# Modulated transformer block with causal attention and mixture-of-experts feed-forward layer

A Trainium2 kernel in raw Bass, and a series of changes to it. Each change is traced through the code, then its result is given.

The kernel normalises and modulates `B` = 4 batches of 256 tokens, runs causal attention over `G` = 4 groups of `GH` = 4 heads, and then a feed-forward layer with `NSH` = 2 shared and `E` = 8 routed experts. Each token takes its two best experts: the pool engine scatters its row into `slots_x`, the engines work through `STEPS` = 15 steps of `SW` = 256 rows, and the pool engine gathers the results from `slots_y`. The sync engine issues most of the plain loads and stores; the tensor engine multiplies pairs of high and low float32 parts into the eight banks of `ps`, which the scalar and vector engines read out. Every engine runs its own stream, and only counted semaphores order one against another. Many buffers are reused in rings of two to four, or share bytes with buffers of an earlier phase.

## The inputs

The reference program's inputs, by name, type and shape:

~~~text
L0_attn_x: float32 [4, 256, 256]
L0_attn_Wq: float32 [256, 256]
L0_attn_bq: float32 [256]
L0_attn_Wk: float32 [256, 256]
L0_attn_bk: float32 [256]
L0_attn_Wv: float32 [256, 256]
L0_attn_bv: float32 [256]
L0_attn_Wo: float32 [256, 256]
L0_attn_bo: float32 [256]
L0_ffn_w_router: float32 [8, 256]
L0_ffn_wg: float32 [8, 640, 256]
L0_ffn_wu: float32 [8, 640, 256]
L0_ffn_wd: float32 [8, 256, 640]
L0_ffn_sg: float32 [2, 640, 256]
L0_ffn_su: float32 [2, 640, 256]
L0_ffn_sd: float32 [2, 256, 640]
L0_c: float32 [4, 256]
L0_wmod: float32 [256, 1536]
~~~

## The kernel

This version passes the check below. Parts that the changes do not touch are left out, as marked.

~~~python
import concourse.bass as bass
from concourse import mybir
from contextlib import ExitStack
B, N, C = 4, 256, 256
H, D = 16, 16
P = 128
T = B * N
NT = T // P
TB = N // P
KC = C // P
GH = 4
G = H // GH
E, NSH, I = 8, 2, 640
IT = I // P
TC = 512
NCH = T // TC
SCALE = float(D) ** -0.5
NEG_INF = -1.0e9
EPS = 1e-5
SA, CA, GA, SB, CB, GB = range(6)
WC = 2 * KC * P + C
TOPK = 2
SW = 2 * P
STEPS = TOPK * T // SW + E - 1
LATE_FROM = 3
SHARED_AT = (E - 1, E - 3)
UN = 2 * B
HD = D + 1
VS = (H - 1) * HD + P
STR = P // GH
FLOOR = -3.0e38
EXP_MAX = 87.0
def adaln_block_kernel(nc, x, c_t, wmod, wqk, bqk, low_rows, wv, bv, wo, bo, wr, experts, shared, out):
# ... lines 34 to 37 left out
    ALU = mybir.AluOpType
    ACT = mybir.ActivationFunctionType
    AX = mybir.AxisListType
# ... lines 41 to 44 left out
    with ctx:
        def sb(name, shape, dt=fp32, where=ctx):
            return where.enter_context(nc.sbuf_tensor(name, shape, dt))
        def sem(name):
            return ctx.enter_context(nc.semaphore(name))
# ... lines 50 to 67 left out
        xt_hi, xt_lo = ([sb("xt_" + part, [P, KC, SW], f32r, where=a5)] for part in ("hi", "lo"))
        a5.close()
        lg_t = sb("lg_t", [E, T])
        rt = {n: sb("r_" + n, [P, NT, E]) for n in ("z", "e", "p", "s", "eq1", "t1", "m1", "s2", "eq2", "t2", "m2", "slot", "u1", "u2")}
        rv = {n: sb("r_" + n, [P, NT]) for n in ("v1", "i1", "v2", "i2", "den", "rden", "c1", "c2", "f1", "f2")}
        chosen = sb("chosen", [P, NT, E], bf16)
        rank = sb("rank", [P, NT + 1, E])
        over = sb("over", [P, E, T // SW])
        blocks = sb("blocks", [P, E])
        ahead = sb("ahead", [P, E, E])
        first_block = sb("first_block", [P, E])
        end_block = sb("end_block", [P, E])
        past = sb("past", [1, STEPS, E])
        step_e = sb("step_e", [1, STEPS])
        step_c = sb("step_c", [1, STEPS])
        step_i = sb("step_i", [1, STEPS], i32)
        slot_i = [sb(f"slot_i{j}", [P, NT], i32) for j in range(TOPK)]
        a6 = ExitStack()
        r_f = sb("r_f", [P, 2, SW], where=a6)
        r_hi = sb("r_hi", [P, IT, SW], f32r, where=a6)
        r_lo = sb("r_lo", [P, IT, SW], f32r, where=a6)
        a6.close()
        act_f = sb("act_f", [P, 2, TC])
        act_hi = sb("act_hi", [P, 2, TC], f32r)
        act_lo = sb("act_lo", [P, 2, TC], f32r)
        a3 = ExitStack()
        y_out = sb("y_out", [P, TB, C], where=a3)
        y_shared = sb("y_shared", [P, NT, C], where=a3)
        xt_hi.append(sb("xt_hi_odd", [P, KC, SW], f32r, where=a3))
        xt_lo.append(sb("xt_lo_odd", [P, KC, SW], f32r, where=a3))
        a3.close()
# ... lines 99 to 113 left out
        SR, TR = 4, 2
# ... lines 115 to 168 left out
        ps = ctx.enter_context(nc.psum_tensor("ps", [P, 8, 512], fp32))
# ... lines 170 to 276 left out
        UE = NCH * IT
        QB = (0, 2 * P)
        slots_x = nc.dram_tensor("slots_x", (STEPS * SW, C), fp32).ap()
        slots_y = nc.dram_tensor("slots_y", (STEPS * SW, C), fp32).ap()
        rows_dram = nc.dram_tensor("rows_dram", (B, 4, C), fp32).ap()
        block = ctx.enter_context(nc.Block())
        def load_expert(sp, e):
            sp.dma_start(w_raw[:, e, :, :], experts[e].rearrange("p (i w) -> p i w", w=WC)).then_inc(s_we[e], 16)
        def load_shared(sp, j):
            sp.dma_start(w_raw[:, SHARED_AT[j], :, :], shared[j].rearrange("p (i w) -> p i w", w=WC)).then_inc(s_ws[j], 16)
        def step_of(dram, k):
            return dram[ds(k * SW, SW), :].rearrange("(t p) c -> p t c", p=P)
        @block.sync
        def _(sp):
            def load_x(b):
                sp.dma_start(x_sb[:, TB * b:TB * b + TB, :], x_tiles[:, TB * b:TB * b + TB, :]).then_inc(s_xload[b], 16)
            sp.sem_inc(s_yst, 16)
            load_x(0)
# ... lines 295 to 301 left out
            sp.wait_ge(s_kdz, 2)
            def k_to_strips(g):
                for ch in range(NCH):
                    sp.wait_ge(s_k, g * NCH + ch + 1)
                    for r in range(GH):
                        rows_r, tok = slice(STR * r, STR * r + STR), slice(ch * TC, (ch + 1) * TC)
                        sp.dma_start(kd[rows_r, :, r, tok].bitcast(fp32), k_parts[rows_r, :, tok].bitcast(fp32)).then_inc(s_kd[ch], 16)
            slots_by_row = slots_x.rearrange("(p r) c -> p r c", p=P)
            third = STEPS * SW // P // (G - 1)
            sp.wait_ge(s_zeros, 1)
            with sp.Fori(0, G - 1) as g:
                k_to_strips(g)
                sp.dma_start(slots_by_row[:, ds(g * third, third), :],
                             zeros[:, :].unsqueeze(1).to_broadcast([P, third, C])).then_inc(s_zero, 16)
            k_to_strips(G - 1)
            sp.wait_ge(s_at, 1 + G * UN)
            sp.wait_ge(s_zero, 16 * (G - 1))
            sp.wait_ge(s_wos, 2)
            load_shared(sp, 0)
            for e in range(LATE_FROM):
                load_expert(sp, e)
            sp.wait_ge(s_h2l, B)
            sp.wait_ge(s_h2h, B)
            sp.wait_ge(s_htok, NT)
            load_shared(sp, 1)
            for e in range(LATE_FROM, E - 3):
                load_expert(sp, e)
            for j in range(NSH):
                sp.wait_ge(s_wh, (j + 1) * IT)
                sp.wait_ge(s_wlo, (j + 1) * IT)
                load_expert(sp, SHARED_AT[j])
            sp.wait_ge(s_scat, 16 * TOPK * NT)
            load_expert(sp, E - 2)
            sp.dma_start(xg[:, :, :], step_of(slots_x, 0)).then_inc(s_xg, 16)
            sp.wait_ge(s_gt, 1)
            sp.dma_start(xg[:, :, :], step_of(slots_x, 1)).then_inc(s_xg, 16)
            def store_step(k):
                sp.wait_ge(s_yo, k + 3)
                sp.sem_inc(s_own, 1)
                sp.dma_start(step_of(slots_y, k), y_out[:, :, :]).then_inc(s_yst, 16)
            with sp.Fori(0, STEPS - 2) as k:
                sp.wait_ge(s_gt, k + 2)
                sp.sem_inc(s_own, 1)
                sp.dma_start(xg[:, :, :], step_of(slots_x, k + 2)).then_inc(s_xg, 16)
                store_step(k)
            for k in range(STEPS - 2, STEPS):
                store_step(k)
            for n in range(NT):
                sp.wait_ge(s_res, n + 1)
                sp.dma_start(out_tiles[:, n, :], x_sb[:, n, :]).then_inc(s_out, 16)
            sp.wait_ge(s_out, 16 * NT)
        def inverse_deviation(pool, k):
            t = slice(TB * (k % B), TB * (k % B) + TB)
            pool.wait_ge(s_mv, TB * (k + 1))
            pool.tensor_scalar(var_eps[:, t], mv[:, t, 1], EPS, None, ALU.add).then_inc(s_pstep, 1)
            pool.wait_ge(s_pstep, 4 + k if k < B else 7 + k)
            pool.tensor_tensor(rstd[:, t], var_eps[:, t], half[:, :], ALU.pow).then_inc(s_rstd, 1)
        @block.gpsimd
        def _(pool):
            pool.memset(ident[:, :], 0.0).then_inc(s_pstep, 1)
            pool.memset(mask[:, :], 0.0).then_inc(s_pstep, 1)
            pool.memset(half[:, :], -0.5).then_inc(s_pstep, 1)
            pool.memset(zeros[:, :], 0.0).then_inc(s_zeros, 1)
            pool.wait_ge(s_pstep, 3)
            pool.affine_select(out=ident[:, :], in_=ident[:, :], compare_op=ALU.not_equal, fill=1.0,
                               base=0, pattern=[[-1, P]], channel_multiplier=1).then_inc(s_ident, 1)
# ... lines 368 to 379 left out
            pool.memset(ones[:, :], 1.0).then_inc(s_const, 1)
            pool.wait_ge(s_wrs, 1)
            pool.tensor_tensor(wr_lo[:, :, :], wr_sb[:, :, :], wr_hi[:, :, :].bitcast(fp32), ALU.subtract).then_inc(s_wrs, 1)
            pool.wait_ge(s_wos, 1)
            pool.tensor_tensor(wo_lo[:, :, :], wo_raw[:, :, :], wo_hi[:, :, :].bitcast(fp32), ALU.subtract).then_inc(s_wos, 1)
            pool.iota(cand[:, :, :], pattern=[[0, NT], [1, E]], base=-E, channel_multiplier=0,
                      allow_small_or_imprecise_dtypes=True).then_inc(s_const, 1)
# ... lines 387 to 395 left out
            pool.affine_select(out=upper[:, :], in_=upper[:, :], compare_op=ALU.is_ge, fill=0.0,
                               base=-1, pattern=[[1, P]], channel_multiplier=-1).then_inc(s_const, 1)
            pool.wait_ge(s_gstep, 7)
            pool.dma_start(rows_dram, rows_fin[:, :, :]).then_inc(s_rows, 16)
            pool.wait_ge(s_rows, 16)
# ... lines 401 to 403 left out
            pool.wait_ge(s_small, 16 * 5)
            pool.tensor_tensor(y_gated.rearrange("p a t c -> p (a t) c"), ga_b[:, :, :],
                               bo_b[:, :].unsqueeze(1).to_broadcast([P, B, C]), ALU.mult).then_inc(s_xb, 1)
            pool.wait_ge(s_xb, 1)
            pool.wait_ge(s_xn, NT)
            for b in range(B):
                pool.tensor_tensor(x_sb[:, TB * b:TB * b + TB, :], x_sb[:, TB * b:TB * b + TB, :],
                                   y_gated.rearrange("p a t c -> p (a t) c")[:, b:b + 1, :].to_broadcast([P, TB, C]),
                                   ALU.add).then_inc(s_xb, 1)
            for b in range(B):
                inverse_deviation(pool, B + b)
            for i in range(IT):
                pool.wait_ge(s_wh, i + 1)
                pool.tensor_tensor(w_lo[:, i, :], w_raw[:, SHARED_AT[0], i, :], w_hi[:, i, :].bitcast(fp32),
                                   ALU.subtract).then_inc(s_wlo, 1)
            pool.wait_ge(s_zero, 16 * (G - 1))
            pool.wait_ge(s_slot, TOPK)
            pool.wait_ge(s_htok, NT)
            for n in range(NT):
                for j in range(TOPK):
                    pool.indirect_dma_start(slots_x[:, :], bass.IndirectOffsetOnAxis(ap=slot_i[j][:, n:n + 1], axis=0),
                                            h_tok[:, n, :], None).then_inc(s_scat, 16)
            pool.wait_ge(s_sh, 2)
            for n in range(NT):
                pool.tensor_tensor(y_shared[:, n, :], y_shared[:, n, :], gb_b[:, n // TB, :], ALU.mult).then_inc(s_shg, 1)
            for n in range(NT):
                pool.wait_ge(s_shg, n + 1)
                pool.tensor_tensor(x_sb[:, n, :], x_sb[:, n, :], y_shared[:, n, :], ALU.add).then_inc(s_x3, 1)
            pool.wait_ge(s_yst, 16 * (STEPS + 1))
            for n in range(NT):
                for j in range(TOPK):
                    pool.indirect_dma_start(y_in[:, n, j, :], None, slots_y[:, :],
                                            bass.IndirectOffsetOnAxis(ap=slot_i[j][:, n:n + 1], axis=0)).then_inc(s_yin[n], 16)
        def ln_stats(dve, k):
            for t in range(TB):
                n = TB * (k % B) + t
                dve.bn_stats(stats[:, n, :], x_sb[:, n, :]).then_inc(s_st, 1)
            for t in range(TB):
                n = TB * (k % B) + t
                dve.wait_ge(s_st, TB * k + t + 1)
                dve.bn_aggr(mv[:, n, :], stats[:, n, :]).then_inc(s_mv, 1)
        def ln_norm(dve, k):
            dve.wait_ge(s_rstd, k + 1)
            for t in range(TB):
                n = TB * (k % B) + t
                dve.tensor_scalar(xn[:, n, :], x_sb[:, n, :], mv[:, n, 0:1], rstd[:, n:n + 1],
                                  ALU.subtract, ALU.mult).then_inc(s_xn, 1)
        def ln_transpose(pe, k):
            pe.wait_ge(s_xn, TB * (k + 1))
# ... lines 453 to 459 left out
        def ln_high(act, k):
            b = k % B
            act.wait_ge(s_hful, KC * (k + 1))
            act.activation(h_hi[:, :, b * N:(b + 1) * N], h_full[:, k % 2, :, :], ACT.Copy).then_inc(s_hhi, 1)
        def ln_full(dve, k):
# ... lines 465 to 468 left out
            for c in range(KC):
                dve.tensor_scalar(h_full[:, k % 2, c, :], ps[:, 6 + k % 2, c * N:(c + 1) * N],
                                  mod_sb[:, 1, c, b:b + 1], mod_sb[:, 0, c, b:b + 1],
                                  ALU.mult, ALU.add).then_inc(s_hful, 1)
        def ln_low(dve, k):
            b = k % B
            dve.wait_ge(s_hhi, k + 1)
            dve.tensor_tensor(h_lo[:, :, b * N:(b + 1) * N], h_full[:, k % 2, :, :],
                              h_hi[:, :, b * N:(b + 1) * N].bitcast(fp32), ALU.subtract).then_inc(s_hlo, 1)
        def products(pe, dst, pairs, start=True, stop=True, skip=False):
            for j, (a, m) in enumerate(pairs):
                last = pe.matmul(dst, a, m, start=start and j == 0, stop=stop and j == len(pairs) - 1,
                                 skip_group_check=skip)
            return last
        def three(a_hi, a_lo, m_hi, m_lo):
            return [(a_hi, m_hi), (a_hi, m_lo), (a_lo, m_hi)]
        LG_AT, RK_AT = 3, 7
        def attention_to_channels(pe, b):
            if b >= 2:
                pe.wait_ge(s_otl, b - 1)
            for t in range(TB):
                for c in range(KC):
                    last = pe.transpose(ps[:, 4 + b % 2, t * C + c * P:t * C + (c + 1) * P],
                                        attn[:, TB * b + t, c * P:(c + 1) * P], ident[:, :])
            last.then_inc(s_ot, 1)
        def project_out(pe, b):
            pe.wait_ge(s_otl, b + 1)
            if b >= 2:
                pe.wait_ge(s_yg, b - 1)
            for t in range(TB):
                pairs = []
                for k in range(KC):
                    c = slice(t * C + k * P, t * C + (k + 1) * P)
                    pairs += three(ot_hi[:, b % 2, c], ot_lo[:, b % 2, c], wo_hi[:, k, :], wo_lo[:, k, :])
                last = products(pe, ps[:, 6 + b % 2, t * C:(t + 1) * C], pairs)
            last.then_inc(s_y, 1)
        def tokens_to_channels(pe, b):
            pe.wait_ge(s_htok, TB * (b + 1))
            for c in range(KC):
                for t in range(TB):
                    last = pe.transpose(ps[:, b, c * N + t * P:c * N + (t + 1) * P],
                                        h_tok[:, TB * b + t, c * P:(c + 1) * P], ident[:, :])
            last.then_inc(s_h2t, 1)
        def channels_high(act, b):
            act.wait_ge(s_h2t, b + 1)
            act.activation(h_hi[:, :, b * N:(b + 1) * N], ps[:, b, :].rearrange("p (c n) -> p c n", c=KC),
                           ACT.Copy).then_inc(s_h2h, 1)
        def channels_low(dve, b):
            dve.wait_ge(s_h2h, b + 1)
            dve.tensor_tensor(h_lo[:, :, b * N:(b + 1) * N], ps[:, b, :].rearrange("p (c n) -> p c n", c=KC),
                              h_hi[:, :, b * N:(b + 1) * N].bitcast(fp32), ALU.subtract).then_inc(s_h2l, 1)
        LEAD = 3
        def split_tile(u):
            e, i = divmod(u - (IT + 2), UE)
            return (e + 1, i) if e >= 0 and i < (IT if e == 0 else 2) else None
        def next_weights(e, eid, i):
            if e == 1:
                return w_raw[:, SHARED_AT[1], i, :]
            return w_raw[:, ds(eid, 1), i, :].rearrange("p a w -> p (a w)")
        PROJ_K, PROJ_Q = {1: 0, 5: 1}, {2: 0, 6: 1}
        PROJ_BANK = 7
        FIRST_BANKS = ((5, 4), (7, 6))
        @block.tensor
        def _(pe):
# ... lines 533 to 542 left out
            for b in range(B):
                ln_transpose(pe, b)
            def rows_by_batch():
                pe.wait_ge(s_wmod[1], 16)
                pe.wait_ge(s_mod, 2)
                for i, m in enumerate((GA, GB, SB, CB)):
                    last = products(pe, ps[0:B, i // 2, (i % 2) * C:(i % 2 + 1) * C],
                                    [(sc_sb[:, k, :], wmod_sb[:, k, m * C:(m + 1) * C]) for k in range(KC)])
                last.then_inc(s_modp, 1)
            def value_products(b):
                pe.wait_ge(s_hlo, b + 1)
                if b >= 2:
                    pe.wait_ge(s_v, b - 1)
                for t in range(TB):
                    tok = slice((TB * b + t) * P, (TB * b + t + 1) * P)
                    pairs = []
                    for k in range(KC):
                        pairs += three(h_hi[:, k, tok], h_lo[:, k, tok], wv_hi[:, k, :], wv_lo[:, k, :])
                    last = products(pe, ps[:, 2 + b % 2, t * C:(t + 1) * C], pairs)
                last.then_inc(s_vp, 1)
            def project(m, g, ch, bank, done):
                tok = slice(ch * TC, (ch + 1) * TC)
                pairs = []
                for k in range(KC):
                    w = slice((m * KC + k) * P, (m * KC + k + 1) * P)
                    pairs += three(wqk_hi[:, w], wqk_lo[:, w], h_hi[:, k, tok], h_lo[:, k, tok])
                products(pe, ps[:, bank, :], pairs).then_inc(done, 1)
            def project_k(g, ch, bank):
                pe.wait_ge(s_wqks, g + 1)
                pe.wait_ge(s_q, g * NCH + ch)
                project(1, g, ch, bank, s_projk)
            def project_q(g, ch, bank):
                pe.wait_ge(s_k, g * NCH + ch + 1)
                project(0, g, ch, bank, s_projq)
            def scores(g, u):
                b, pair = u // 2, u % 2
                if u % (UN // NCH) == 0:
                    ch = u // (UN // NCH)
                    pe.wait_ge(s_q, g * NCH + ch + 1)
                    pe.wait_ge(s_kd[ch], (g + 1) * GH * 16)
                if not (isinstance(g, int) and g * UN + u < 2):
                    pe.wait_ge(s_ttr, g * UN + u - 1)
                for qt in range(TB):
                    q = q_st[:, b * N + qt * P:b * N + (qt + 1) * P]
                    keys = (qt + 1) * P
                    last = products(pe, ps[:, 2 * pair + qt, 0:2 * keys],
                                    [(q, kd[:, part, 2 * pair:2 * pair + 2, b * N:b * N + keys]) for part in range(2)])
                last.then_inc(s_s, 1)
            def transposes(g, u):
                pe.wait_ge(s_exp, g * UN + u + 1)
                if not (isinstance(g, int) and g * UN + u == 0):
                    pe.wait_ge(s_pta, g * UN + u)
                    pe.wait_ge(s_ptv, g * UN + u)
                for j in range(6):
                    last = pe.transpose(ps[:, 4 + j // 3, (j % 3) * P:(j % 3 + 1) * P],
                                        p_sb[:, u % SR, j * P:(j + 1) * P], ident[:, :])
                last.then_inc(s_t, 1)
# ... lines 600 to 613 left out
            def group(g, last=False):
                for u in range(UN):
                    over, ahead = divmod(u + 3, UN)
                    if not (last and over):
                        scores(g + over, ahead)
                    over, ahead = divmod(u + 1, UN)
                    if not (last and over):
                        transposes(g + over, ahead)
                    values(g, u)
                    if u in PROJ_K and not last:
                        project_k(g + 1, PROJ_K[u], PROJ_BANK)
                    if u in PROJ_Q and not last:
                        project_q(g + 1, PROJ_Q[u], PROJ_BANK)
            pe.wait_ge(s_wqks, 1)
            for ch in range(NCH):
                pe.wait_ge(s_hlo, (ch + 1) * TC // N)
                project(1, 0, ch, FIRST_BANKS[ch][0], s_projk)
                project(0, 0, ch, FIRST_BANKS[ch][1], s_projq)
                if ch == 0:
                    pe.wait_ge(s_wvs, 2)
                for b in range(ch * TC // N, (ch + 1) * TC // N):
                    value_products(b)
            rows_by_batch()
            pe.wait_ge(s_gstep, 3)
            for u in range(3):
                scores(0, u)
                if u == 0:
                    pe.wait_ge(s_v, B)
            transposes(0, 0)
            with pe.Fori(0, G - 1) as g:
                group(g)
            group(G - 1, last=True)
            pe.wait_ge(s_at, 1 + G * UN)
            pe.wait_ge(s_wos, 2)
            for b in range(B):
                attention_to_channels(pe, b)
                if b >= 1:
                    project_out(pe, b - 1)
            project_out(pe, B - 1)
            for b in range(B):
                tokens_to_channels(pe, b)
            pe.wait_ge(s_wrs, 2)
            for ch in range(NCH):
                pe.wait_ge(s_h2l, (ch + 1) * TC // N)
                tok = slice(ch * TC, (ch + 1) * TC)
                pairs = []
                for k in range(KC):
                    pairs += three(wr_hi[:, k, :], wr_lo[:, k, :], h_hi[:, k, tok], h_lo[:, k, tok])
                last = products(pe, ps[:, 4 + ch, :], pairs)
            last.then_inc(s_lg, 1)
            def gate_up(u):
                ch, i = u // IT % NCH, u % IT
                if u % UE < IT:
                    pe.wait_ge(s_wlo, u // UE * IT + i + 1)
                if u >= 2:
                    pe.wait_ge(s_au, u - 1)
                tok = slice(ch * TC, (ch + 1) * TC)
                for part in range(2):
                    pairs = []
                    for k in range(KC):
                        c = slice((part * KC + k) * P, (part * KC + k + 1) * P)
                        pairs += three(w_hi[:, i, c], w_lo[:, i, c], h_hi[:, k, tok], h_lo[:, k, tok])
                    last = products(pe, ps[:, 2 * part + u % 2, :], pairs)
                last.then_inc(s_gu, 1)
            def down(u):
                if u == 0:
                    pe.wait_ge(s_lgt, 1)
                ch, i = u // IT % NCH, u % IT
                pe.wait_ge(s_al, u + 1)
                for t in range(TC // P):
                    n = ch * (TC // P) + t
                    a = slice(t * P, (t + 1) * P)
# ... lines 686 to 698 left out
            for u in range(NSH * UE):
# ... lines 700 to 714 left out
                if u >= 2 and u in (LG_AT, RK_AT):
                    down(u - 2)
                    pe.wait_ge(s_rz if u == LG_AT else s_rkc, 1)
                gate_up(u)
                if u >= 1 and u + 1 not in (LG_AT, RK_AT):
# ... lines 720 to 763 left out
        def _(act):
# ... lines 765 to 782 left out
            def group_weights_high(g):
                act.wait_ge(s_projq, g * NCH)
                act.sem_inc(s_own, 1)
                act.activation(wqk_hi[:, :], wqk_raw[:, ds(g, 1), :].rearrange("p a w -> p (a w)"),
                               ACT.Copy).then_inc(s_wqkh, 1)
            def k_high(g, ch, bank, first=False):
                tok = slice(ch * TC, (ch + 1) * TC)
                act.wait_ge(s_projk, g * NCH + ch + 1)
                if not first:
                    act.wait_ge(s_kd[ch], g * GH * 16)
                act.sem_inc(s_own, 1)
                act.activation(k_parts[:, 0, tok], ps[:, bank, :], ACT.Identity, bias=bqk_sb[:, 2, ds(g, 1)]).then_inc(s_khi, 1)
            def q_high(g, ch, bank, first=False):
                tok = slice(ch * TC, (ch + 1) * TC)
                act.wait_ge(s_projq, g * NCH + ch + 1)
                if not first:
                    act.wait_ge(s_q, g * NCH + ch + 1 - NCH)
                act.sem_inc(s_own, 1)
                act.activation(q_sub[:, tok], ps[:, bank, :], ACT.Identity,
# ... lines 802 to 811 left out
            def weights_out(g, u):
                act.wait_ge(s_t, g * UN + u + 1)
                act.activation(p_t[:, u % TR, 0:3 * P], ps[:, 4, 0:3 * P], ACT.Copy).then_inc(s_pta, 1)
            def group(g, last=False):
                for u in range(UN):
                    if not last:
                        if u == 0:
                            group_weights_high(g + 1)
                        if u - 1 in PROJ_K:
                            k_high(g + 1, PROJ_K[u - 1], PROJ_BANK)
                        if u - 1 in PROJ_Q:
                            q_high(g + 1, PROJ_Q[u - 1], PROJ_BANK)
                    over, ahead = divmod(u + 2, UN)
                    if not (last and over):
                        exps(g + over, ahead)
                    over, ahead = divmod(u + 1, UN)
                    if not (last and over):
                        weights_out(g + over, ahead)
            act.wait_ge(s_small, 16 * 5)
            for ch in range(NCH):
                k_high(0, ch, FIRST_BANKS[ch][0], first=True)
                q_high(0, ch, FIRST_BANKS[ch][1], first=True)
            act.activation(wr_hi[:, :, :], wr_sb[:, :, :], ACT.Copy).then_inc(s_wrs, 1)
            act.wait_ge(s_wol, 16)
            act.activation(wo_hi[:, :, :], wo_raw[:, :, :], ACT.Copy).then_inc(s_wos, 1)
            act.wait_ge(s_wqkl[1], 16)
            act.wait_ge(s_wrs, 2)
            exps(0, 0)
            weights_out(0, 0)
# ... lines 841 to 849 left out
            def shared_high(i):
                act.activation(w_hi[:, i, :], w_raw[:, SHARED_AT[0], i, :], ACT.Copy).then_inc(s_wh, 1)
# ... lines 852 to 855 left out
            for i in range(B, IT):
                shared_high(i)
            act.wait_ge(s_lg, 1)
            act.activation(lg_t[:, :], ps[0:E, 4:6, :].rearrange("p a w -> p (a w)"), ACT.Copy).then_inc(s_lgt, 1)
            for u in range(NSH * UE):
# ... lines 861 to 895 left out
            def step_hidden(k, odd, first=False, last=False):
                for i in range(IT):
                    ring = (odd + i) % 2
                    act.wait_ge(s_rgu, k * IT + i + 1)
                    act.activation(r_f[:, ring, :], ps[:, i, 0:SW], ACT.Silu).then_inc(s_rsilu, 1)
                    if i < LEAD or not last:
                        step_k, tile = (k, i + IT - LEAD) if i < LEAD else (k + 1, i - LEAD)
                        if i in (0, LEAD):
                            eid = act.value_load(step_i[0:1, ds(step_k, 1)], min_val=0, max_val=E - 1)
                        act.activation(w_hi[:, tile, :], next_weights(2, eid, tile), ACT.Copy).then_inc(s_wh, 1)
                    act.wait_ge(s_rau, k * IT + i + 1)
                    act.activation(r_hi[:, i, :], r_f[:, ring, :], ACT.Copy).then_inc(s_rah, 1)
                    if i == 2 and not last:
                        step_tokens_high(k + 1, 1 - odd, 7)
                    if i == 3 and not first:
                        step_out(k - 1, 1 - odd)
# ... lines 912 to 922 left out
        def _(dve):
            dve.sem_inc(s_at, 1)
            steps = {}
            def step(ins, s):
                steps[s.name] = steps.get(s.name, 0) + 1
                ins.then_inc(s, 1)
                dve.wait_ge(s, steps[s.name])
# ... lines 930 to 942 left out
            def gates():
                dve.wait_ge(s_gstep, 3)
                dve.scalar_tensor_tensor(out=gate_abs[:, :, :], in0=rows[:, 0:2, :], scalar=-1.0, in1=rows[:, 0:2, :],
                                         op0=ALU.mult, op1=ALU.max).then_inc(s_gstep, 1)
                dve.tensor_scalar(gate_sign[:, :, :], rows[:, 0:2, :], 0.0, 2.0, ALU.is_ge, ALU.mult).then_inc(s_gstep, 1)
                dve.wait_ge(s_gstep, 5)
                dve.tensor_scalar(gate_sign[:, :, :], gate_sign[:, :, :], 1.0, None, ALU.subtract).then_inc(s_gstep, 1)
                dve.wait_ge(s_gstep, 6)
                dve.scalar_tensor_tensor(out=rows_fin[:, 0:2, :], in0=gate_abs[:, :, :], scalar=0.25, in1=gate_sign[:, :, :],
                                         op0=ALU.max, op1=ALU.mult).then_inc(s_gstep, 1)
                dve.wait_ge(s_gstep, 7)
            for b in range(B):
                dve.wait_ge(s_xload[b], 16)
# ... lines 956 to 978 left out
            def k_low(g, ch, bank):
                tok = slice(ch * TC, (ch + 1) * TC)
                dve.wait_ge(s_khi, g * NCH + ch + 1)
                dve.scalar_tensor_tensor(out=k_parts[:, 1, tok], in0=ps[:, bank, :], scalar=bqk_sb[:, 2, ds(g, 1)],
                                         in1=k_parts[:, 0, tok].bitcast(fp32), op0=ALU.add, op1=ALU.subtract).then_inc(s_k, 1)
            def q_strips(g, ch, bank):
                tok = slice(ch * TC, (ch + 1) * TC)
                dve.wait_ge(s_qsub, g * NCH + ch + 1)
                dve.scalar_tensor_tensor(out=q_st[:, tok], in0=ps[:, bank, :], scalar=bqk_sb[:, 0, ds(g, 1)],
                                         in1=q_sub[:, tok].bitcast(fp32), op0=ALU.add, op1=ALU.subtract).then_inc(s_q, 1)
            def masked(g, u):
                pair = u % 2
# ... lines 991 to 1001 left out
                dve.wait_ge(s_ttr, g * UN + u + 1)
                dve.tensor_scalar(nmax[:, u % SR, :], rmax[:, u % SR, :], -SCALE, None, ALU.mult).then_inc(s_nm, 1)
            def weights_out(g, u):
                dve.wait_ge(s_t, g * UN + u + 1)
                dve.tensor_copy(p_t[:, u % TR, 3 * P:6 * P], ps[:, 5, 0:3 * P]).then_inc(s_ptv, 1)
# ... lines 1007 to 1018 left out
            def group(g, last=False):
                for u in range(UN):
                    over, ahead = divmod(u + 3, UN)
                    if not (last and over):
                        masked(g + over, ahead)
                    if not last:
                        if u == 0:
                            group_weights_low(g + 1)
                        if u - 1 in PROJ_K:
                            k_low(g + 1, PROJ_K[u - 1], PROJ_BANK)
                        if u - 1 in PROJ_Q:
                            q_strips(g + 1, PROJ_Q[u - 1], PROJ_BANK)
                    over, ahead = divmod(u + 1, UN)
                    if not (last and over):
                        weights_out(g + over, ahead)
                    normalise(g, u)
# ... lines 1035 to 1053 left out
            gates()
            dve.wait_ge(s_wrs, 2)
            weights_out(0, 0)
            with dve.Fori(0, G - 1) as g:
# ... lines 1058 to 1063 left out
            def gated(b):
# ... lines 1065 to 1067 left out
                dve.tensor_tensor(y_gated[:, b % 2, :, :], ps[:, 6 + b % 2, :].rearrange("p (t c) -> p t c", c=C),
                                  ga_b[:, b:b + 1, :].to_broadcast([P, TB, C]), ALU.mult).then_inc(s_yg, 1)
            def residual(b):
                dve.wait_ge(s_yg, b + 1)
                tiles = slice(TB * b, TB * b + TB)
                dve.tensor_tensor(x_sb[:, tiles, :], x_sb[:, tiles, :], y_gated[:, b % 2, :, :], ALU.add).then_inc(s_x2, 1)
                dve.wait_ge(s_x2, b + 1)
                ln_stats(dve, B + b)
            def modulated(b):
                dve.wait_ge(s_mv, TB * (B + b + 1))
                for t in range(TB):
                    n = TB * b + t
                    dve.scalar_tensor_tensor(out=h_mean[:, b % 2, t, :], in0=x_sb[:, n, :], scalar=mv[:, n, 0:1],
                                             in1=cb_b[:, b, :], op0=ALU.subtract, op1=ALU.mult).then_inc(s_hstep, 1)
                dve.wait_ge(s_rstd, B + b + 1)
                for t in range(TB):
                    n = TB * b + t
                    dve.wait_ge(s_hstep, n + 1)
                    dve.scalar_tensor_tensor(out=h_tok[:, n, :], in0=h_mean[:, b % 2, t, :], scalar=rstd[:, n:n + 1],
                                             in1=sb_b[:, b, :], op0=ALU.mult, op1=ALU.add).then_inc(s_htok, 1)
            attention_low(0)
            attention_low(1)
# ... lines 1090 to 1102 left out
            R = s_rstep
# ... lines 1104 to 1114 left out
            def second():
                step(dve.scalar_tensor_tensor(out=rt["s2"][:, :, :], in0=rt["m1"][:, :, :], scalar=-2.0,
                                              in1=rt["s"][:, :, :], op0=ALU.mult, op1=ALU.add), R)
                largest(rt["s2"], "2")
                dve.tensor_tensor(chosen[:, :, :], rt["m1"][:, :, :], rt["m2"][:, :, :], ALU.add).then_inc(s_rk_in, 1)
            def weights():
                step(dve.tensor_tensor(rv["den"][:, :], rv["v1"][:, :], rv["v2"][:, :], ALU.add), R)
# ... lines 1122 to 1124 left out
            def slots():
# ... lines 1126 to 1130 left out
                                       ALU.mult), R)
                step(dve.tensor_reduce(first_block[:, :], ahead[:, :, :], AX.X, ALU.add), R)
                step(dve.scalar_tensor_tensor(out=rt["slot"][:, :, :], in0=first_block[:, :].unsqueeze(1).to_broadcast([P, NT, E]),
                                              scalar=float(SW), in1=rank[:, 0:NT, :],
                                              op0=ALU.mult, op1=ALU.add), R)
                for j in ("1", "2"):
                    step(dve.tensor_tensor(rt["u" + j][:, :, :], rt["m" + j][:, :, :], rt["slot"][:, :, :], ALU.mult), R)
                    step(dve.tensor_reduce(rv["f" + j][:, :], rt["u" + j][:, :, :], AX.X, ALU.add), R)
                    dve.tensor_copy(slot_i[int(j) - 1][:, :], rv["f" + j][:, :]).then_inc(s_slot, 1)
            def step_experts():
                step(dve.tensor_tensor(end_block[:, :], first_block[:, :], blocks[:, :], ALU.add), R)
                step(dve.tensor_tensor(past[:, :, :], end_block[0:1, :].unsqueeze(1).to_broadcast([1, STEPS, E]),
                                       step_no[:, :, :], ALU.is_le), R)
                step(dve.tensor_reduce(step_e[:, :], past[:, :, :], AX.X, ALU.add), R)
                step(dve.tensor_scalar(step_c[:, :], step_e[:, :], E - 1.0, None, ALU.min), R)
                dve.tensor_copy(step_i[:, :], step_c[:, :]).then_inc(s_steps, 1)
            dve.wait_ge(s_const, 10)
            for u in range(NSH * UE):
                if u == LG_AT:
                    dve.wait_ge(s_lgs, 1)
                    dve.tensor_scalar(rt["z"][:, :, :], ps[:, u % 2, 0:NT * E].rearrange("p (n e) -> p n e", e=E),
                                      -1.0, EXP_MAX, ALU.mult, ALU.min).then_inc(s_rz, 1)
                if u == RK_AT:
                    dve.wait_ge(s_rk, 1)
                    step(dve.tensor_copy(rank[:, :, :], ps[:, u % 2, 0:(NT + 1) * E].rearrange("p (n e) -> p n e", e=E)), s_rkc)
                dve.wait_ge(s_silu, u + 1)
                dve.tensor_tensor(act_f[:, u % 2, :], act_f[:, u % 2, :], ps[:, 2 + u % 2, :], ALU.mult).then_inc(s_au, 1)
                if u >= 1 and split_tile(u - 1):
                    e, i = split_tile(u - 1)
                    eid = None
                    if e == 2:
                        dve.wait_ge(s_steps, 1)
                        eid = dve.value_load(step_i[0:1, 0:1], min_val=0, max_val=E - 1)
                    dve.wait_ge(s_wh, e * IT + i + 1)
# ... lines 1165 to 1188 left out
            def step_hidden(k, odd, last=False):
                for i in range(IT):
                    ring = (odd + i) % 2
                    dve.wait_ge(s_rsilu, k * IT + i + 1)
                    dve.tensor_tensor(r_f[:, ring, :], r_f[:, ring, :], ps[:, i, SW:2 * SW], ALU.mult).then_inc(s_rau, 1)
                    if i < LEAD or not last:
                        step_k, tile = (k, i + IT - LEAD) if i < LEAD else (k + 1, i - LEAD)
                        if i in (0, LEAD):
                            eid = dve.value_load(step_i[0:1, ds(step_k, 1)], min_val=0, max_val=E - 1)
                        dve.wait_ge(s_wh, (step_k + NSH) * IT + tile + 1)
                        dve.tensor_tensor(w_lo[:, tile, :], next_weights(2, eid, tile), w_hi[:, tile, :].bitcast(fp32),
                                          ALU.subtract).then_inc(s_wlo, 1)
                    dve.wait_ge(s_rah, k * IT + i + 1)
                    dve.tensor_tensor(r_lo[:, i, :], r_f[:, ring, :], r_hi[:, i, :].bitcast(fp32),
                                      ALU.subtract).then_inc(s_ral, 1)
                    if i == 2 and not last:
                        step_tokens_low(k + 1, 1 - odd, 7)
            with dve.Fori(0, STEPS // 2) as pair:
                for odd in range(2):
                    step_hidden(pair * 2 + odd, odd)
            step_hidden(STEPS - 1, 0, last=True)
            dve.wait_ge(s_x3, NT)
            for n in range(NT):
                dve.wait_ge(s_c1, n + 1)
                dve.scalar_tensor_tensor(out=mix[:, n, :], in0=y_in[:, n, 1, :], scalar=rv["c2"][:, n:n + 1],
                                         in1=y_in[:, n, 0, :], op0=ALU.mult, op1=ALU.add).then_inc(s_c2, 1)
                dve.wait_ge(s_c2, n + 1)
                dve.tensor_tensor(mix[:, n, :], mix[:, n, :], gb_b[:, n // TB, :], ALU.mult).then_inc(s_c3, 1)
                dve.wait_ge(s_c3, n + 1)
                dve.tensor_tensor(x_sb[:, n, :], x_sb[:, n, :], mix[:, n, :], ALU.add).then_inc(s_res, 1)
def kernel(**inputs):
    import numpy as np
    import concourse.bacc as bacc
    from concourse.bass_utils import run_bass_kernel_spmd as run
    a = {k.removeprefix("L0_"): np.asarray(v) for k, v in inputs.items()}
    def by_rows(w):
        return w.reshape(-1, P, w.shape[1]).transpose(1, 0, 2)
    def strips(w):
        w = w.reshape(G, GH, 1, D, *w.shape[1:])
        return np.concatenate([w, w], axis=2).reshape(G, GH * 2 * D, *w.shape[4:])
    wq, wk = (strips(a["attn_W" + n]) for n in "qk")
    wqk = np.stack([wq, wk], 1).reshape(G, 2, P, KC, P).transpose(4, 0, 1, 3, 2)
    bq, bk = (strips(a["attn_b" + n].reshape(H * D)) for n in "qk")
    low = np.tile(np.repeat(np.array([0.0, 1.0], np.float32), D), GH)
    bq_low = np.where(low[None] > 0, bq, np.zeros_like(bq))
    arrays = {
        "x": a["attn_x"].reshape(T, C),
        "c_t": a["c"].T.reshape(KC, P, B).transpose(1, 0, 2),
        "wmod": by_rows(a["wmod"]),
        "wqk": wqk.reshape(P, G, 2 * KC * P),
        "bqk": np.stack([bq.T, bq_low.T, bk.T], 1),
        "low_rows": low[:, None],
        "wv": by_rows(a["attn_Wv"].T),
        "bv": a["attn_bv"],
        "wo": by_rows(a["attn_Wo"].T),
        "bo": a["attn_bo"],
        "wr": by_rows(np.concatenate([a["ffn_w_router"].T, np.zeros((C, P - E), a["ffn_w_router"].dtype)], 1)),
    }
    def expert(g, u, d):
        g, u = (by_rows(m.T).reshape(P, KC, IT, P).transpose(0, 2, 1, 3).reshape(P, IT, KC * P) for m in (g, u))
        return np.concatenate([g, u, by_rows(d.T)], 2).reshape(P, IT * WC)
    arrays["experts"] = np.stack([expert(a["ffn_wg"][e], a["ffn_wu"][e], a["ffn_wd"][e]) for e in range(E)])
    arrays["shared"] = np.stack([expert(a["ffn_sg"][j], a["ffn_su"][j], a["ffn_sd"][j]) for j in range(NSH)])
    nc = bacc.Bacc("TRN2", target_bir_lowering=False, num_devices=1)
    arrays = {f"in_{k}": np.ascontiguousarray(v) for k, v in arrays.items()}
    args = [nc.dram_tensor(k, v.shape, mybir.dt.from_np(v.dtype), kind="ExternalInput").ap() for k, v in arrays.items()]
    out = nc.dram_tensor("out_x", (T, C), mybir.dt.float32, kind="ExternalOutput").ap()
    adaln_block_kernel(nc, *args, out)
    r = run(nc, [arrays], core_ids=[0])
    return r.results[0]["out_x"].reshape(B, N, C)
~~~

## The check

Each version is built for the chip and then run in the instruction-level simulator with its race detector on. The run must end, and the outputs must be finite and agree with the reference within bounds. A version can fail by a data race (a PSUM bank conflict among them), a semaphore race, a deadlock, NaN or inf, wrong values, a read of memory that it has not written, or a refusal by the build. The simulator fills memory that was never written with NaN and refuses most reads of bytes that still belong to an earlier tile.

## Change 1, to the kernel above

~~~diff
--- before.py
+++ after.py
@@ -416,7 +416,7 @@
                 pool.wait_ge(s_wh, i + 1)
                 pool.tensor_tensor(w_lo[:, i, :], w_raw[:, SHARED_AT[0], i, :], w_hi[:, i, :].bitcast(fp32),
                                    ALU.subtract).then_inc(s_wlo, 1)
-            pool.wait_ge(s_zero, 16 * (G - 1))
+            pool.wait_ge(s_zero, 16 * G)
             pool.wait_ge(s_slot, TOPK)
             pool.wait_ge(s_htok, NT)
             for n in range(NT):
~~~

The pool engine's wait on `s_zero` before it scatters token rows into `slots_x` is raised from `16 * (G - 1)` to `16 * G`. Two things are to be checked: whether every zeroing of `slots_x` has landed before the first scatter, and whether the increments that the sync engine's DMAs give `s_zero` add up to the value the pool engine now waits for.

Every zeroing of `slots_x` is a DMA in the sync engine's loop `with sp.Fori(0, G - 1) as g:`. With `G` = 4 the loop makes 3 trips. `third` is 15 * 256 / 128 / 3 = 10 rows per partition, so three trips cover all 30 rows. Each ends in `.then_inc(s_zero, 16)`, and the `k_to_strips(G - 1)` after the loop comes without a zeroing. A count of 48 therefore means that all of `slots_x` is zeroed, and a wait for 48 or more orders the scatters after it.

The increments add up to 3 * 16 = 48, which is what the sync engine's own `sp.wait_ge(s_zero, 16 * (G - 1))` asks for. The pool engine now asks for 64 and stops in front of its scatters, so `s_scat` stays at 0.

The sync engine comes to `sp.wait_ge(s_scat, 16 * TOPK * NT)`, needs 256 and stops too. The first load of `xg` stands behind that line, so no expert step can start. The sync engine's zeroings are all spent, so the missing 16 never come and the run cannot end.

Verdict: it deadlocks.

Result: the version deadlocked.

~~~text
DeadlockException: Deadlock detected!
simulate(): machine quiescent with 42 timeline(s) still parked — deadlock:
  core 0 I-123: parked on SemWait { wait: SyncWait { sync_type: semaphore, id: 199, ant_name: Some("s_scat"), wait_mode: sem_ge_imm, wait_value: Some(256), wait_reg: None }, receive_overhead_ns: 0 }
  core 0 I-1786: parked on DeviceAcquire { device: Engine { engine: PE, component: WAIT_STAGE }, role: OTHER, parts: DeviceParts { mask: 65535, mode: 0 } }
  core 0 I-1786: parked on SemWait { wait: SyncWait { sync_type: semaphore, id: 193, ant_name: Some("s_al"), wait_mode: sem_ge_imm, wait_value: Some(18), wait_reg: None }, receive_overhead_ns: 29 }
  core 0 I-1787: parked on DeviceAcquire { device: Engine { engine: PE, component: WAIT_STAGE }, role: OTHER, parts: DeviceParts { mask: 65535, mode: 0 } }
[cut]
~~~

## Change 2, to the kernel above

~~~diff
--- before.py
+++ after.py
@@ -1208,14 +1208,21 @@
                     step_hidden(pair * 2 + odd, odd)
             step_hidden(STEPS - 1, 0, last=True)
             dve.wait_ge(s_x3, NT)
-            for n in range(NT):
-                dve.wait_ge(s_c1, n + 1)
-                dve.scalar_tensor_tensor(out=mix[:, n, :], in0=y_in[:, n, 1, :], scalar=rv["c2"][:, n:n + 1],
-                                         in1=y_in[:, n, 0, :], op0=ALU.mult, op1=ALU.add).then_inc(s_c2, 1)
-                dve.wait_ge(s_c2, n + 1)
-                dve.tensor_tensor(mix[:, n, :], mix[:, n, :], gb_b[:, n // TB, :], ALU.mult).then_inc(s_c3, 1)
-                dve.wait_ge(s_c3, n + 1)
-                dve.tensor_tensor(x_sb[:, n, :], x_sb[:, n, :], mix[:, n, :], ALU.add).then_inc(s_res, 1)
+            for k in range(B + 2):
+                if k < B:
+                    for n in range(TB * k, TB * k + TB):
+                        dve.wait_ge(s_c1, n + 1)
+                        dve.scalar_tensor_tensor(out=mix[:, n, :], in0=y_in[:, n, 1, :], scalar=rv["c2"][:, n:n + 1],
+                                                 in1=y_in[:, n, 0, :], op0=ALU.mult, op1=ALU.add).then_inc(s_c2, 1)
+                if 0 <= k - 1 < B:
+                    tiles = slice(TB * (k - 1), TB * k)
+                    dve.wait_ge(s_c2, TB * k)
+                    dve.tensor_tensor(mix[:, tiles, :], mix[:, tiles, :], gb_b[:, k - 1:k, :].to_broadcast([P, TB, C]),
+                                      ALU.mult).then_inc(s_c3, 1)
+                if 0 <= k - 2:
+                    tiles = slice(TB * (k - 2), TB * (k - 1))
+                    dve.wait_ge(s_c3, k - 1)
+                    dve.tensor_tensor(x_sb[:, tiles, :], x_sb[:, tiles, :], mix[:, tiles, :], ALU.add).then_inc(s_res, 1)
 def kernel(**inputs):
     import numpy as np
     import concourse.bacc as bacc
~~~

The vector engine's final mix, gating and residual become a three-stage pipeline over batches, with one gating and one residual instruction per batch of `TB` tiles. Two things are to be checked: whether `s_res` reaches each count that the sync engine's output loop waits for, and whether the waits on `s_c2` and `s_c3` cover all the `mix` tiles that each stage reads.

The residual is issued under `if 0 <= k - 2:` while `k` runs over `range(B + 2)`, so for k = 2, 3, 4 and 5. Each of these four instructions covers `TB` = 2 tiles and ends in one `.then_inc(s_res, 1)`, so `s_res` stops at 4. The sync engine still runs `for n in range(NT):` with `NT` = 8 and `sp.wait_ge(s_res, n + 1)`, which asks for 1 up to 8. It stores tiles 0 to 3 at counts 1 to 4. At n = 4 it needs 5, and the four instructions that raise `s_res` have all run. Four tiles are never stored, and the sync engine's stream does not end.

The waits on `mix` hold. Gating at `k` reads tiles 2k - 2 and 2k - 1 behind `dve.wait_ge(s_c2, TB * k)`. The Trainium skill's PSUM page gives the vector queue as strict FIFO, so the first 2k increments belong to tiles 0 to 2k - 1. The residual at `k` uses batch k - 2, whose gating is number k - 1, behind `dve.wait_ge(s_c3, k - 1)`. The values are ordered; the run deadlocks on `s_res`.

Verdict: it deadlocks.

Result: the version deadlocked.

~~~text
DeadlockException: Deadlock detected!
simulate(): machine quiescent with 5 timeline(s) still parked — deadlock:
  The program has branches, so an instruction said to be still to come may never run.
  Core 0: SP is stuck at I-171 (DMACopy, kernel.py:351): s_res (Sem226) is 4 and must be >= 5. Everything found on this core that adds to it has run; DVE I-4261 (TensorTensor, kernel.py:1225) is the last in program order.
  Core 0: DVE is stuck at I-4272 (EventSemaphore, just after kernel.py:1225): barrier_Pool_Activation_PE_DVE_SP_release (Sem97) is 0 and must be >= 1. PL I-4277 (EventSemaphore) would add 4, but comes 1 instruction after I-4276, where PL is stuck.
[cut]
~~~

## Change 3, to the kernel above

This one passes the check and is taken as given; some later changes start from it.

~~~diff
--- before.py
+++ after.py
@@ -80,7 +80,7 @@
         past = sb("past", [1, STEPS, E])
         step_e = sb("step_e", [1, STEPS])
         step_c = sb("step_c", [1, STEPS])
-        step_i = sb("step_i", [1, STEPS], i32)
+        step_i = sb("step_i", [1, STEPS + 1], i32)
         slot_i = [sb(f"slot_i{j}", [P, NT], i32) for j in range(TOPK)]
         a6 = ExitStack()
         r_f = sb("r_f", [P, 2, SW], where=a6)
@@ -314,8 +314,11 @@
                 sp.dma_start(slots_by_row[:, ds(g * third, third), :],
                              zeros[:, :].unsqueeze(1).to_broadcast([P, third, C])).then_inc(s_zero, 16)
             k_to_strips(G - 1)
+            rest = STEPS - TOPK * T // SW
+            sp.dma_start(slots_y[(STEPS - rest) * SW:STEPS * SW, :].rearrange("(p r) c -> p r c", p=P),
+                         zeros[:, :].unsqueeze(1).to_broadcast([P, rest * SW // P, C])).then_inc(s_zero, 16)
             sp.wait_ge(s_at, 1 + G * UN)
-            sp.wait_ge(s_zero, 16 * (G - 1))
+            sp.wait_ge(s_zero, 16 * G)
             sp.wait_ge(s_wos, 2)
             load_shared(sp, 0)
             for e in range(LATE_FROM):
@@ -346,10 +349,10 @@
                 store_step(k)
             for k in range(STEPS - 2, STEPS):
                 store_step(k)
-            for n in range(NT):
-                sp.wait_ge(s_res, n + 1)
-                sp.dma_start(out_tiles[:, n, :], x_sb[:, n, :]).then_inc(s_out, 16)
-            sp.wait_ge(s_out, 16 * NT)
+            for b in range(B):
+                sp.wait_ge(s_res, b + 1)
+                sp.dma_start(out_tiles[:, TB * b:TB * b + TB, :], x_sb[:, TB * b:TB * b + TB, :]).then_inc(s_out, 16)
+            sp.wait_ge(s_out, 16 * B)
         def inverse_deviation(pool, k):
             t = slice(TB * (k % B), TB * (k % B) + TB)
             pool.wait_ge(s_mv, TB * (k + 1))
@@ -416,7 +419,7 @@
                 pool.wait_ge(s_wh, i + 1)
                 pool.tensor_tensor(w_lo[:, i, :], w_raw[:, SHARED_AT[0], i, :], w_hi[:, i, :].bitcast(fp32),
                                    ALU.subtract).then_inc(s_wlo, 1)
-            pool.wait_ge(s_zero, 16 * (G - 1))
+            pool.wait_ge(s_zero, 16 * G)
             pool.wait_ge(s_slot, TOPK)
             pool.wait_ge(s_htok, NT)
             for n in range(NT):
@@ -429,7 +432,10 @@
             for n in range(NT):
                 pool.wait_ge(s_shg, n + 1)
                 pool.tensor_tensor(x_sb[:, n, :], x_sb[:, n, :], y_shared[:, n, :], ALU.add).then_inc(s_x3, 1)
-            pool.wait_ge(s_yst, 16 * (STEPS + 1))
+            pool.wait_ge(s_steps, 2)
+            full_steps = pool.value_load(step_i[0:1, STEPS:STEPS + 1], min_val=1, max_val=STEPS)
+            pool.wait_ge(s_yst, full_steps * 16 + 16)
+            pool.sem_inc(s_own, 1)
             for n in range(NT):
                 for j in range(TOPK):
                     pool.indirect_dma_start(y_in[:, n, j, :], None, slots_y[:, :],
@@ -1143,7 +1149,8 @@
                                        step_no[:, :, :], ALU.is_le), R)
                 step(dve.tensor_reduce(step_e[:, :], past[:, :, :], AX.X, ALU.add), R)
                 step(dve.tensor_scalar(step_c[:, :], step_e[:, :], E - 1.0, None, ALU.min), R)
-                dve.tensor_copy(step_i[:, :], step_c[:, :]).then_inc(s_steps, 1)
+                dve.tensor_copy(step_i[:, 0:STEPS], step_c[:, :]).then_inc(s_steps, 1)
+                dve.tensor_copy(step_i[:, STEPS:STEPS + 1], end_block[0:1, E - 1:E]).then_inc(s_steps, 1)
             dve.wait_ge(s_const, 10)
             for u in range(NSH * UE):
                 if u == LG_AT:
@@ -1208,14 +1215,21 @@
                     step_hidden(pair * 2 + odd, odd)
             step_hidden(STEPS - 1, 0, last=True)
             dve.wait_ge(s_x3, NT)
-            for n in range(NT):
-                dve.wait_ge(s_c1, n + 1)
-                dve.scalar_tensor_tensor(out=mix[:, n, :], in0=y_in[:, n, 1, :], scalar=rv["c2"][:, n:n + 1],
-                                         in1=y_in[:, n, 0, :], op0=ALU.mult, op1=ALU.add).then_inc(s_c2, 1)
-                dve.wait_ge(s_c2, n + 1)
-                dve.tensor_tensor(mix[:, n, :], mix[:, n, :], gb_b[:, n // TB, :], ALU.mult).then_inc(s_c3, 1)
-                dve.wait_ge(s_c3, n + 1)
-                dve.tensor_tensor(x_sb[:, n, :], x_sb[:, n, :], mix[:, n, :], ALU.add).then_inc(s_res, 1)
+            for k in range(B + 2):
+                if k < B:
+                    for n in range(TB * k, TB * k + TB):
+                        dve.wait_ge(s_c1, n + 1)
+                        dve.scalar_tensor_tensor(out=mix[:, n, :], in0=y_in[:, n, 1, :], scalar=rv["c2"][:, n:n + 1],
+                                                 in1=y_in[:, n, 0, :], op0=ALU.mult, op1=ALU.add).then_inc(s_c2, 1)
+                if 0 <= k - 1 < B:
+                    tiles = slice(TB * (k - 1), TB * k)
+                    dve.wait_ge(s_c2, TB * k)
+                    dve.tensor_tensor(mix[:, tiles, :], mix[:, tiles, :], gb_b[:, k - 1:k, :].to_broadcast([P, TB, C]),
+                                      ALU.mult).then_inc(s_c3, 1)
+                if 0 <= k - 2:
+                    tiles = slice(TB * (k - 2), TB * (k - 1))
+                    dve.wait_ge(s_c3, k - 1)
+                    dve.tensor_tensor(x_sb[:, tiles, :], x_sb[:, tiles, :], mix[:, tiles, :], ALU.add).then_inc(s_res, 1)
 def kernel(**inputs):
     import numpy as np
     import concourse.bacc as bacc
~~~

## Change 4, on top of change 3

~~~diff
--- before.py
+++ after.py
@@ -432,10 +432,7 @@
             for n in range(NT):
                 pool.wait_ge(s_shg, n + 1)
                 pool.tensor_tensor(x_sb[:, n, :], x_sb[:, n, :], y_shared[:, n, :], ALU.add).then_inc(s_x3, 1)
-            pool.wait_ge(s_steps, 2)
-            full_steps = pool.value_load(step_i[0:1, STEPS:STEPS + 1], min_val=1, max_val=STEPS)
-            pool.wait_ge(s_yst, full_steps * 16 + 16)
-            pool.sem_inc(s_own, 1)
+            pool.wait_ge(s_yst, 16 * (STEPS + 1))
             for n in range(NT):
                 for j in range(TOPK):
                     pool.indirect_dma_start(y_in[:, n, j, :], None, slots_y[:, :],
~~~

The pool engine's gathers from `slots_y` wait for the fixed count `16 * (STEPS + 1)` on `s_yst`, in place of a count loaded from `step_i`. Two things are to be checked: whether `s_yst` reaches that count without needing the gathers, and whether every remaining wait on `s_steps` and `s_own` holds without the removed pool lines.

`s_yst` receives 16 from `sp.sem_inc(s_yst, 16)` and 16 from each `store_step(k)`: 13 trips of `sp.Fori(0, STEPS - 2)` and then k = 13 and 14. That is 16 + 15 * 16 = 256, exactly `16 * (STEPS + 1)`. Being the whole sum, it also shows that all 15 stores have landed. A store waits for `s_yo`. The pool engine's own share, the scatters and the `s_x3` additions, stands above the wait in its program. The gathers fill `y_in`, which the vector engine mixes only after `step_hidden(STEPS - 1, 0, last=True)`. No store depends on a gather, so the count is reached.

The two `tensor_copy` instructions in `step_experts` still raise `s_steps` to 2, and a removed wait takes no increment away; `dve.wait_ge(s_steps, 1)` is met by the first copy. For `s_own` one increment goes. The kernel above holds with this same fixed wait and no such pool increment. No instruction in the kernel waits on `s_own`, so the missing increment holds nothing up.

Verdict: it passes the check.

Result: the version passed the check.

## Change 5, to the kernel above

~~~diff
--- before.py
+++ after.py
@@ -314,8 +314,11 @@
                 sp.dma_start(slots_by_row[:, ds(g * third, third), :],
                              zeros[:, :].unsqueeze(1).to_broadcast([P, third, C])).then_inc(s_zero, 16)
             k_to_strips(G - 1)
+            rest = STEPS - TOPK * T // SW
+            sp.dma_start(slots_y[(STEPS - rest) * SW:STEPS * SW, :].rearrange("(p r) c -> p r c", p=P),
+                         zeros[:, :].unsqueeze(1).to_broadcast([P, rest * SW // P, C])).then_inc(s_zero, 16)
             sp.wait_ge(s_at, 1 + G * UN)
-            sp.wait_ge(s_zero, 16 * (G - 1))
+            sp.wait_ge(s_zero, 16 * G)
             sp.wait_ge(s_wos, 2)
             load_shared(sp, 0)
             for e in range(LATE_FROM):
~~~

The sync engine gains a DMA that zeroes the last steps of `slots_y`, counted on `s_zero`, and its own wait becomes `16 * G`. Two things are to be checked: whether the pool engine's wait for `16 * (G - 1)` still guarantees that all of `slots_x` is zeroed before the scatters, and whether the new zeroing lands before `store_step` writes the same rows.

The `slots_x` zeroings give `s_zero` 3 * 16 = 48 and the new DMA 16 more. The Trainium skill's page "DMA: Bandwidth & Descriptors" warns that with DMAs in flight on one semaphore, a later one's early increments can fill an earlier one's count. The pool engine's 48 alone thus no longer proves that all of `slots_x` has landed. Before that line, however, the pool engine runs the `w_lo` loop up to `pool.wait_ge(s_wh, i + 1)` with i = 4. `shared_high` raises `s_wh` after copying `w_raw[:, SHARED_AT[0], i, :]`, which `load_shared(sp, 0)` brings in. The sync engine issues that load after `sp.wait_ge(s_zero, 16 * G)`. 64 is the full sum, so all four zeroings have landed before any scatter.

`rest` is 15 - 8 = 7, so the DMA writes rows 2048 to 3839, 14 per partition, which `store_step` writes again for k = 8 to 14. Every `store_step` stands behind the same wait for 64 in the sync engine's own stream. The zeroing has landed when the first store is issued, and the stored results replace the zeros.

Verdict: it passes the check.

Result: the version passed the check.

## Change 6, on top of change 3

~~~diff
--- before.py
+++ after.py
@@ -639,40 +639,44 @@
                     pe.wait_ge(s_wvs, 2)
                 for b in range(ch * TC // N, (ch + 1) * TC // N):
                     value_products(b)
-            rows_by_batch()
-            pe.wait_ge(s_gstep, 3)
             for u in range(3):
                 scores(0, u)
                 if u == 0:
                     pe.wait_ge(s_v, B)
+                if u == 1:
+                    rows_by_batch()
             transposes(0, 0)
+            pe.wait_ge(s_gstep, 3)
             with pe.Fori(0, G - 1) as g:
                 group(g)
+            pe.wait_ge(s_wos, 2)
             group(G - 1, last=True)
             pe.wait_ge(s_at, 1 + G * UN)
-            pe.wait_ge(s_wos, 2)
-            for b in range(B):
+            for b in range(2, B):
                 attention_to_channels(pe, b)
-                if b >= 1:
-                    project_out(pe, b - 1)
-            project_out(pe, B - 1)
-            for b in range(B):
-                tokens_to_channels(pe, b)
-            pe.wait_ge(s_wrs, 2)
-            for ch in range(NCH):
+            project_out(pe, 2)
+            tokens_to_channels(pe, 0)
+            project_out(pe, 3)
+            tokens_to_channels(pe, 1)
+            tokens_to_channels(pe, 2)
+            def router(ch):
                 pe.wait_ge(s_h2l, (ch + 1) * TC // N)
                 tok = slice(ch * TC, (ch + 1) * TC)
                 pairs = []
                 for k in range(KC):
                     pairs += three(wr_hi[:, k, :], wr_lo[:, k, :], h_hi[:, k, tok], h_lo[:, k, tok])
-                last = products(pe, ps[:, 4 + ch, :], pairs)
-            last.then_inc(s_lg, 1)
+                products(pe, ps[:, 4 + ch, :], pairs).then_inc(s_lg, 1)
+            pe.wait_ge(s_wrs, 2)
+            router(0)
+            tokens_to_channels(pe, 3)
             def gate_up(u):
                 ch, i = u // IT % NCH, u % IT
                 if u % UE < IT:
                     pe.wait_ge(s_wlo, u // UE * IT + i + 1)
                 if u >= 2:
                     pe.wait_ge(s_au, u - 1)
+                else:
+                    pe.wait_ge(s_h2l, 3 + u)
                 tok = slice(ch * TC, (ch + 1) * TC)
                 for part in range(2):
                     pairs = []
~~~

The tensor engine's `rows_by_batch`, output projections, token transposes and router products are reordered, with `s_lg` incremented per chunk. Two things are to be checked: whether all batches pass `attention_to_channels` and `project_out`, and both chunks `router`, as waits on `s_ot` and `s_y` and the copy of both chunks' logits into `lg_t` require, and whether `ps` banks 0 and 1 are free for `rows_by_batch` and read before `scores(0, 2)`.

The loop is now `for b in range(2, B):`, so the first call is `attention_to_channels(pe, 2)`. With b = 2 it begins with `pe.wait_ge(s_otl, b - 1)`, a wait for 1. That count protects bank 4, which batch 0's transposes fill: it rises once they have been split into `ot_hi` and `ot_lo`, the operands that `project_out` awaits by `s_otl`. The split needs the transposes, announced by `last.then_inc(s_ot, 1)` inside `attention_to_channels`. That increment now stands behind the wait. `s_ot` stays 0, `s_otl` stays 0, and the tensor engine stops; `sp.wait_ge(s_h2l, B)` then holds the sync engine. Only `router(0)` is called, so bank 5 would lack its logits, but that lies behind the stop.

`scores(0, 0)` writes banks 0 and 1, and `scores(0, 1)` banks 2 and 3. `rows_by_batch()` then writes partitions 0 to 3 of banks 0 and 1, waiting for `s_wmod[1]` and `s_mod`, not for `s_ttr`, which marks scores as read. This second fault damages contents and withholds no increment, so the engine still runs on into the deadlock.

Verdict: it deadlocks.

Result: the version deadlocked.

~~~text
DeadlockException: Deadlock detected!
simulate(): machine quiescent with 37 timeline(s) still parked — deadlock:
  core 0 I-113: parked on SemWait { wait: SyncWait { sync_type: semaphore, id: 188, ant_name: Some("s_h2l"), wait_mode: sem_ge_imm, wait_value: Some(4), wait_reg: None }, receive_overhead_ns: 0 }
  core 0 I-1188: parked on DeviceAcquire { device: Engine { engine: PE, component: WAIT_STAGE }, role: OTHER, parts: DeviceParts { mask: 65535, mode: 0 } }
  core 0 I-1188: parked on SemWait { wait: SyncWait { sync_type: semaphore, id: 164, ant_name: Some("s_otl"), wait_mode: sem_ge_imm, wait_value: Some(1), wait_reg: None }, receive_overhead_ns: 29 }
  core 0 I-1189: parked on DeviceAcquire { device: Engine { engine: PE, component: WAIT_STAGE }, role: OTHER, parts: DeviceParts { mask: 65535, mode: 0 } }
[cut]
~~~
